# A change to a kernel

A Trainium2 kernel in raw Bass. Each change is traced through the code before it is run; then its result is given, and at the end why.

## The inputs

From the reference program:

~~~python
kernel_name = 'mk_flamingo_gated_d1_seqx_r4_9ecc74'
~~~

The reference program's inputs, by name, type and shape:

~~~text
x: float32 [16, 128, 512]
ctx_2048: float32 [16, 128, 512]
g_xattn: float32 [1]
g_ffn: float32 [1]
L0_xattn_Wq: float32 [128, 128]
L0_xattn_bq: float32 [128]
L0_xattn_Wk: float32 [128, 128]
L0_xattn_bk: float32 [128]
L0_xattn_Wv: float32 [128, 128]
L0_xattn_bv: float32 [128]
L0_xattn_Wo: float32 [128, 128]
L0_xattn_bo: float32 [128]
L0_ffn_gate_up_packed: int32 [2816, 64]
L0_ffn_gate_up_scales: float16 [4, 2816]
L0_ffn_down_packed: int32 [512, 176]
L0_ffn_down_scales: float16 [11, 512]
~~~

## The kernel

This version passes the check below. Parts that the changes do not touch are left out, as marked.

~~~python
from contextlib import ExitStack
import numpy as np
import concourse.bass as bass
from concourse import mybir
ALU = mybir.AluOpType
ACT = mybir.ActivationFunctionType
AXIS_X = mybir.AxisListType.X
F32 = mybir.dt.float32
F32R = mybir.dt.float32r
BF16 = mybir.dt.bfloat16
F16 = mybir.dt.float16
FP8E3 = mybir.dt.float8e3
U32 = mybir.dt.uint32
P = 128
B = 16
T = 512
HEADS = 8
KC = P // HEADS
ROT = KC // 2
KT = T // P
INNER = 1408
IT = INNER // P
GU = 2 * INNER // P
LN_EPS = 1e-5
RMS_EPS = 1e-6
SCORE_SCALE = KC ** -0.5
STACK = 64
PARTS = 3
MAX_ROW = P - 1
OFF = -200.0
QUAD = 4
GROUP = 4
GU_WORDS, DN_WORDS = GU * T // 8, KT * INNER // 8
WORDS = GU_WORDS + DN_WORDS
PIECES = (slice(0, GU_WORDS // 2), slice(GU_WORDS // 2, GU_WORDS), slice(GU_WORDS, WORDS))
UNITS = 4
RING = 3
TILES = HEADS * KT
PER_SLOT = TILES // (UNITS * QUAD)
HALF_LOADS = 10
SPLIT_STORES = 2
def score_tiles(unit, slot):
    ahead, n = (2, 0) if unit == UNITS - 1 else (1, unit + 1)
    first = (n * QUAD + slot) * PER_SLOT
    return ahead, list(range(first, first + PER_SLOT))
def bank_before(at, n):
    return at - (RING if n >= RING else TILES - max(m for m in range(TILES) if m % RING == n) + n)
def turn_of(b, p):
    return b // 2 if isinstance(b, int) else (b - p) // 2
def attend(nc, d, keep):
    with ExitStack() as ctx:
        sb = lambda name, shape, dt: ctx.enter_context(nc.sbuf_tensor(name, shape, dt))
        ps = lambda name, shape, dt: ctx.enter_context(nc.psum_tensor(name, shape, dt))
        sem = lambda name: ctx.enter_context(nc.semaphore(name))
        two = range(2)
# ... lines 56 to 66 left out
        stats = [sb(f"stats{p}", [P, 6], F32) for p in two]
        moments = [sb(f"moments{p}", [P, 2], F32) for p in two]
        rstd = [sb(f"rstd{p}", [P, 2], F32) for p in two]
        proj = [sb(f"proj{p}", [P, 2, T], F32) for p in two]
        swap = [sb(f"swap{p}", [P, T], F32) for p in two]
        split = [sb(f"split{p}", [P, 2, 2, T], F32R) for p in two]
        q_stack = [sb(f"q_stack{p}", [P, HEADS, T], F32R) for p in two]
        k_stack = [sb(f"k_stack{p}", [P, HEADS // 2, T], F32R) for p in two]
        v_ones = [sb(f"v_ones{p}", [P, KT, HEADS, 2 * KC], F32) for p in two]
        x_res = [sb(f"x_res{p}", [P, T], F32) for p in two]
        probs = [sb(f"probs{p}", [P, QUAD, 2, T], F32) for p in two]
        row_max = [sb(f"row_max{p}", [P, HEADS, KT], F32) for p in two]
        neg_max = [sb(f"neg_max{p}", [HEADS * KT, P], F32R) for p in two]
        sums_of = sb("pv_sb", [P, T], F32)
        scale_of = sb("scale_of", [P, T], F32)
        heads_out = sb("heads_out", [P, T], F32)
        quad_out1 = sb("quad_out1", [P, T], F32)
        other_rows = sb("other_rows", [P, 2], F32)
        attn = sb("attn", [P, T], F32)
        wo = sb("wo", [P, P], F32)
        bias_o, gate_bias = sb("bias_o", [P, 1], F32), sb("gate_bias", [P, 1], F32)
        gate_in = sb("gate_in", [P, 2], F32)
# ... lines 89 to 98 left out
        misc_ps = ps("misc_ps", [P, T], F32)
# ... lines 100 to 126 left out
        heads = sem("heads1")
        rests = sem("rests1")
        stored = [sem(f"stored{p}") for p in two]
        v_ready = sem("v_ready")
        half_in = [[sem(f"half_in{p}{h}") for h in two] for p in two]
        x_in = [sem(f"x_in{p}") for p in two]
        scored = sem("scored")
        maxed = sem("maxed")
        max_turned = sem("max_turned")
        max_neg = sem("max_neg")
        max_in = [sem(f"max_in{p}") for p in two]
        st_done = sem("st_done")
        expd = sem("expd")
        pv_done = sem("pv_done")
        pv_out = sem("pv_out")
        passed = sem("passed")
        sums_up = sem("sums_up")
        logs = sem("logs")
        inverses = sem("inverses")
        quad_up = sem("quad_up")
        quad_done = sem("quad_done")
        mixed = sem("mixed")
        attn_ok = sem("attn_ok")
        x_ok = sem("x_ok")
        x_stored = [sem(f"x_stored{p}") for p in two]
        v_cols = [slice(q * KC, (q + 1) * KC) for q in two]
        spread = [[(1 - q) * KC + i % KC for i in range(2 * KC)] for q in two]
        partner = [(i // ROT) * ROT + (i + ROT // 2) % ROT for i in range(32)]
        WEIGHTS, CONSTS, BLANKS = 16 * 3, 16 * 8, 4
        CONSTS_BIAS, CONSTS_ONES, CONSTS_ALL = 5, 7, 8
        half = IT // 2
        parts_of_values = [(vals, rows, part_of, piece, odd) for odd in two for vals, rows, part_of, piece in (
            (keep["gu_vals"], slice(0, half), IT, 0), (keep["gu_vals"], slice(half, IT), IT, 0),
            (keep["gu_vals"], slice(IT, IT + half), IT, 1), (keep["gu_vals"], slice(IT + half, GU), IT, 1),
            (keep["dn_vals"], slice(0, KT // 2), KT, 2), (keep["dn_vals"], slice(KT // 2, KT), KT, 2))]
        starting = lambda b, n: isinstance(b, int) and b < n
        with nc.Block() as block:
            def load_inputs(sp, b, p):
                sp.dma_start(xt[p][:], d["x"][bass.ds(b, 1)].rearrange("a p t -> (a p) t")).then_inc(loaded[p], 16)
                sp.dma_start(ct[p][:], d["ctx"][bass.ds(b, 1)].rearrange("a p t -> (a p) t")).then_inc(loaded[p], 16)
            def load_cv(sp, b):
                sp.dma_start(cv[:], d["ctx"][bass.ds(b, 1)].rearrange("a p t -> (a p) t")).then_inc(cv_in, 16)
            def store_split(sp, b, p):
                sp.wait_ge(rests, 2 * b + 2)
                for w in two:
                    rows = keep["qk_dram"][bass.ds(b, 1), :, :, w * ROT:(w + 1) * ROT].rearrange("a q h c s t -> (a q h) c (s t)")
                    sp.dma_start(rows, split[p][:, w].bitcast(F32).rearrange("p s t -> p (s t)")).then_inc(stored[p], 16)
            def load_half(sp, b, p, h):
                sp.wait_ge(stored[p], turn_of(b, p) * 16 * SPLIT_STORES + 16 * SPLIT_STORES)
                slots = slice(2 * h, 2 * h + 2)
                both = slice(0, 2 * KC)
                for stack, which, parts in ((q_stack, 0, ((0, 1, both), (2 * KC, 1, slice(0, 2 * KC, 2)))),
# ... lines 179 to 181 left out
                    for odd in two:
                        for row, step, take in parts:
                            n = len(range(2 * KC)[take])
                            at = STACK * odd + row
                            rows = stack[p][at:at + (n - 1) * step + 1:step, :, :].bitcast(F32)
                            if which == 0:
                                rows = rows.rearrange("c (j two) t -> c j two t", two=2)[:, :, odd, :]
                            sp.dma_start(rows[:, slots, :], src[odd, take, slots, :]).then_inc(half_in[p][h], 16)
            def load_max(sp, b, p):
                sp.wait_ge(max_neg, b + 1)
                sp.dma_start(q_stack[p][MAX_ROW:MAX_ROW + 1, :, :].bitcast(F32).rearrange("a h t -> a (h t)"),
                             neg_max[p][:].bitcast(F32)).then_inc(max_in[p], 16)
            def load_x(sp, b, p):
                sp.dma_start(x_res[p][:], d["x"][bass.ds(b, 1)].rearrange("a p t -> (a p) t")).then_inc(x_in[p], 16)
            def store_x(sp, b, p):
                sp.wait_ge(x_ok, b + 1)
                sp.dma_start(keep["x_dram"][bass.ds(b, 1)].rearrange("a p t -> (a p) t"), x_res[p][:]).then_inc(x_stored[p], 16)
            def sync_step(sp, b, p, left):
                if left and not starting(b, 1):
                    sp.wait_ge(st_done, b * TILES)
                    load_half(sp, b + 1, 1 - p, 1)
                if left:
                    sp.wait_ge(v_done, b + 1)
                    load_cv(sp, b + 1)
                if left >= 4:
                    sp.wait_ge(pass_done, b + 3)
                    load_inputs(sp, b + 4, p)
                if not starting(b, 2):
                    store_x(sp, b - 2, p)
                if left >= 2:
                    sp.wait_ge(st_done, b * TILES + TILES // 2)
                    load_half(sp, b + 2, p, 0)
                if left >= 3:
                    store_split(sp, b + 3, 1 - p)
                if not starting(b, 2):
                    sp.wait_ge(x_stored[p], turn_of(b, p) * 16)
                    load_x(sp, b, p)
                if left:
                    load_max(sp, b + 1, 1 - p)
            @block.sync
            def _(sp):
# ... lines 223 to 237 left out
                for n in range(2):
                    rows = slice(n * INNER, (n + 1) * INNER)
                    sp.dma_start(packed[:, PIECES[n]].rearrange("p (t w) -> p t w", t=IT),
                                 d["gate_up_packed"][rows, :].rearrange("(t p) w -> p t w", p=P)).then_inc(packed_in[n], 16)
                sp.dma_start(packed[:, PIECES[2]].rearrange("p (t w) -> p t w", t=KT),
                             d["down_packed"].rearrange("(t p) w -> p t w", p=P)).then_inc(packed_in[2], 16)
# ... lines 244 to 256 left out
                for b in two:
                    sync_step(sp, b, b, B - 1 - b)
                with sp.Fori(1, B // 2 - 2) as i:
                    for p in two:
                        sync_step(sp, i * 2 + p, p, 4)
                for b in range(B - 4, B):
                    sync_step(sp, b, b % 2, B - 1 - b)
                for b in (B - 2, B - 1):
                    store_x(sp, b, b % 2)
                for p in two:
                    sp.wait_ge(x_stored[p], 16 * (B // 2))
            def project_rot(pe, n, p, out):
                pe.wait_ge(normed, n + 1)
                pe.wait_ge(loaded[p], turn_of(n, p) * 32 + 32)
                for rows, w, x in ((halves[0], wq, xn), (halves[1], wk, ct)):
                    last = nc.tensor.matmul(out[rows], w[:, halves[0]], x[p][:], start=True, stop=True)
                last.then_inc(rot_done, 1)
            def project_pass(pe, n, p, out):
                for rows, w, x in ((halves[0], wq, xn), (halves[1], wk, ct)):
                    last = nc.tensor.matmul(out[rows], w[:, halves[1]], x[p][:], start=True, stop=True)
                last.then_inc(pass_done, 1)
            def project_v(pe, b):
                pe.wait_ge(cv_in, b * 16 + 16)
                for k in range(KT):
                    last = nc.tensor.matmul(misc_ps[:, k * P:(k + 1) * P], cv[:, k * P:(k + 1) * P], wv[:], start=True, stop=True)
                last.then_inc(v_done, 1)
            def score(pe, b, p, tiles):
                rows = slice(0, MAX_ROW)
                for n in tiles:
                    head, qt = n // KT, n % KT
                    at = b * TILES + n
                    if n % (TILES // 2) == 0:
                        pe.wait_ge(half_in[p][n // (TILES // 2)], turn_of(b, p) * 16 * HALF_LOADS + 16 * HALF_LOADS)
                    if not (starting(b, 1) and n < RING):
                        pe.wait_ge(maxed, bank_before(at, n) + 1)
                    nc.tensor.matmul(s_ps[n % RING][:], q_stack[p][rows, head, qt * P:(qt + 1) * P],
                                     k_stack[p][rows, head // 2, :], start=True, stop=True).then_inc(scored, 1)
            def turn_max(pe, b, p):
                pe.wait_ge(maxed, b * TILES + TILES)
                pe.wait_ge(v_ready, b + 1)
                nc.tensor.transpose(misc_ps[0:HEADS * KT, 0:P], row_max[p][:].rearrange("p h k -> p (h k)"),
                                    keep["ident"][:]).then_inc(max_turned, 1)
# ... lines 299 to 313 left out
            def mix(pe, b):
                pe.wait_ge(quad_done, b * 2 + 2)
                nc.tensor.matmul(misc_ps[:], wo[:], heads_out[:], start=True, stop=True).then_inc(mixed, 1)
            def misc_free(pe, b):
                if starting(b, 2):
                    pe.wait_ge(max_neg, b + 1)
                else:
                    pe.wait_ge(attn_ok, b - 1)
            def tensor_step(pe, b, p, left):
                for unit in range(UNITS):
                    for slot in range(QUAD):
                        ahead, tiles = score_tiles(unit, slot)
                        if ahead > left:
                            tiles = []
                        score(pe, b + ahead, (p + ahead) % 2, tiles[:1])
                        if unit == 0 and slot == 0:
                            pe.wait_ge(max_in[p], turn_of(b, p) * 16 + 16)
                        head = (unit // 2) * QUAD + slot
                        for k in range(2):
                            n = 2 * (unit * QUAD + slot) + k
                            if not (starting(b, 1) and n < RING):
                                pe.wait_ge(expd, bank_before(b * TILES + n, n) + 1)
                            kt = 2 * (unit % 2) + k
                            nc.tensor.matmul(st_ps[n % RING][:], k_stack[p][:, head // 2, kt * P:(kt + 1) * P],
                                             q_stack[p][:, head, :], start=True, stop=True).then_inc(st_done, 1)
                        score(pe, b + ahead, (p + ahead) % 2, tiles[1:])
                        if unit == UNITS - 1 and slot == 0 and left:
# ... lines 341 to 357 left out
                        if unit == 3 and slot == 2 and not starting(b, 1):
                            if left:
                                pe.wait_ge(max_neg, b + 2)
                            else:
                                misc_free(pe, b)
                            mix(pe, b - 1)
            @block.tensor
            def _(pe):
# ... lines 366 to 373 left out
                pe.wait_ge(scales_f32, 2)
                nc.tensor.transpose(pv_ps[:, 0:KT * GU], gu_sc32[:], keep["ident"][0:KT * GU, 0:KT * GU]).then_inc(scales_t, 1)
                nc.tensor.transpose(pv_ps[:, KT * GU:KT * GU + IT * KT], dn_sc32[:],
                                    keep["ident"][0:IT * KT, 0:IT * KT]).then_inc(scales_t, 1)
# ... lines 378 to 393 left out
            def inverse_dev(act, n, p):
                act.wait_ge(stat, n * 2 + 2)
                nc.scalar.activation(rstd[p][:, 0:1], moments[p][:, 1:2], ACT.Ln, bias=eps[:]).then_inc(var_log, 1)
                act.wait_ge(var_log, n + 1)
                nc.scalar.activation(rstd[p][:, 1:2], rstd[p][:, 0:1], ACT.Exp, scale=-0.5).then_inc(dev, 1)
            def bias_rot(act, n, p, rot_ps):
                act.wait_ge(rot_done, n + 1)
                nc.scalar.activation(proj[p][:, 0], rot_ps, ACT.Identity, bias=bias[:, 0:1], scale=scale[:]).then_inc(biased, 1)
            def bias_pass(act, n, p, pass_ps):
                act.wait_ge(pass_done, n + 1)
                if not starting(n, 2):
                    act.wait_ge(rests, n * 2 - 3)
                nc.scalar.activation(proj[p][:, 1], pass_ps, ACT.Identity, bias=bias[:, 1:2], scale=scale[:]).then_inc(biased, 1)
            def head_pass(act, n, p, pass_ps):
                if not starting(n, 2):
                    act.wait_ge(stored[p], turn_of(n, p) * 16 * SPLIT_STORES)
                nc.scalar.activation(split[p][:, 1, 0], pass_ps, ACT.Identity, bias=bias[:, 1:2], scale=scale[:]).then_inc(heads, 1)
            def head_rot(act, n, p):
                act.wait_ge(rotated, n + 1)
                nc.scalar.activation(split[p][:, 0, 0], swap[p][:], ACT.Copy).then_inc(heads, 1)
            def quad_out(act, b, quad):
                act.wait_ge(pv_done, b * UNITS + 2 * quad + 2)
                if not (starting(b, 1) and quad == 0):
                    act.wait_ge(quad_done, b * 2 + quad)
                nc.scalar.activation(sums_of[:], pv_ps[:], ACT.Copy).then_inc(pv_out, 1)
            def quad_inverse(act, b, quad):
                act.wait_ge(sums_up, b * 2 + quad + 1)
                nc.scalar.activation(scale_of[:], scale_of[:], ACT.Ln).then_inc(logs, 1)
                act.wait_ge(logs, b * 2 + quad + 1)
                nc.scalar.activation(scale_of[:], scale_of[:], ACT.Exp, bias=other_rows[:, quad:quad + 1], scale=-1.0).then_inc(inverses, 1)
            def gate(act, b):
                act.wait_ge(mixed, b + 1)
                if not starting(b, 1):
                    act.wait_ge(x_ok, b)
                nc.scalar.activation(attn[:], misc_ps[:], ACT.Identity, bias=gate_bias[:], scale=keep["gates"][:, 0:1]).then_inc(attn_ok, 1)
# ... lines 429 to 486 left out
            def statistics(dve, n, p):
                dve.wait_ge(loaded[p], turn_of(n, p) * 32 + 32)
                nc.vector.bn_stats(stats[p][:], xt[p][:]).then_inc(stat, 1)
                dve.wait_ge(stat, n * 2 + 1)
                dve.sem_inc(passed, 1)
                nc.vector.bn_aggr(moments[p][:], stats[p][:]).then_inc(stat, 1)
            def normalise(dve, n, p):
                dve.wait_ge(dev, n + 1)
                if not starting(n, 2):
                    dve.wait_ge(pass_done, n - 1)
                nc.vector.tensor_scalar(xn[p][:], xt[p][:], moments[p][:, 0:1], rstd[p][:, 1:2], ALU.subtract,
                                        ALU.mult).then_inc(normed, 1)
            def find_partners(dve, n, p):
                dve.wait_ge(biased, n * 2 + 1)
                if not starting(n, 2):
                    dve.wait_ge(rests, n * 2 - 2)
                dve.sem_inc(passed, 1)
                nc.vector.stream_shuffle(swap[p][:], proj[p][:, 0], partner).then_inc(swapped, 1)
            def take_v(dve, b, p):
                dve.wait_ge(v_done, b + 1)
                if not starting(b, 2):
                    dve.wait_ge(pv_done, b * UNITS - UNITS)
                for q in two:
                    quad = slice(q * QUAD, (q + 1) * QUAD)
                    last = nc.vector.tensor_tensor(
                        v_ones[p][:, :, quad, v_cols[q]], misc_ps[:].rearrange("p (k h c) -> p k h c", k=KT, c=KC)[:, :, quad, :],
                        bias_v[:].rearrange("p (h c) -> p h c", c=KC)[:, quad, :].unsqueeze(1).to_broadcast([P, KT, QUAD, KC]),
                        ALU.add)
                last.then_inc(v_ready, 1)
            def maxima(dve, b, p, tiles):
                for n in tiles:
                    head, qt = n // KT, n % KT
                    dve.wait_ge(scored, b * TILES + n + 1)
                    if n == 0 and not starting(b, 2):
                        dve.wait_ge(max_turned, b - 1)
                    nc.vector.tensor_reduce(row_max[p][:, head, qt:qt + 1], s_ps[n % RING][:], AXIS_X,
                                            ALU.max).then_inc(maxed, 1)
            def negate(dve, b, p):
                dve.wait_ge(max_turned, b + 1)
                if not starting(b, 2):
                    dve.wait_ge(max_in[p], turn_of(b, p) * 16)
                nc.vector.tensor_scalar(neg_max[p][:], misc_ps[0:HEADS * KT, 0:P], -1.0, None, ALU.mult).then_inc(max_neg, 1)
            def quad_sums(dve, b, quad):
                dve.wait_ge(pv_out, b * 2 + quad + 1)
                dve.sem_inc(passed, 1)
                nc.vector.stream_shuffle(scale_of[:], sums_of[:], spread[quad]).then_inc(sums_up, 1)
            def nibble_values(dve, n):
                vals, rows, part_of, piece, odd = parts_of_values[n]
                by = (part_a, part_b)[odd][:, PIECES[piece]].bitcast(FP8E3).rearrange("p (t c) -> p t c", t=part_of)
                first = rows.start - (IT if piece == 1 else 0)
                nc.vector.tensor_copy(vals[:, rows, odd, :], by[:, first:first + rows.stop - rows.start, :]).then_inc(vals_ok, 1)
            def vector_step(dve, b, p, left):
                for unit in range(UNITS):
# ... lines 540 to 559 left out
            def _(dve):
# ... lines 561 to 566 left out
                for column in two:
                    nc.vector.tensor_scalar(bias[:, column:column + 1], bias[:, column:column + 1], scale[:], None,
                                            ALU.mult).then_inc(consts, 1)
                for p in two:
                    nc.vector.memset(v_ones[p][:], 1.0).then_inc(consts, 1)
# ... lines 572 to 583 left out
                dve.wait_ge(gated, 1)
                nc.vector.tensor_tensor(gate_bias[:], bias_o[:], keep["gates"][:, 0:1], ALU.mult).then_inc(consts, 1)
                for n, w in enumerate(PIECES):
                    dve.wait_ge(packed_in[n], 16)
# ... lines 588 to 594 left out
                    nc.vector.tensor_tensor(part_a[:, w], part_a[:, w], sign[:, w], ALU.bitwise_or).then_inc(bits, 1)
                    nc.vector.tensor_scalar(packed[:, w], packed[:, w], 0x80808080, None, ALU.bitwise_and).then_inc(bits, 1)
                    dve.wait_ge(bits, 6 * n + 5)
                    nc.vector.tensor_tensor(part_b[:, w], part_b[:, w], packed[:, w], ALU.bitwise_or).then_inc(bits, 1)
                dve.wait_ge(scales_t, 2)
                nc.vector.tensor_copy(keep["gu_sc"][:].rearrange("p g t -> p (g t)"), pv_ps[:, 0:KT * GU]).then_inc(scales_ok, 1)
                nc.vector.tensor_copy(keep["dn_sc"][:].rearrange("p g t -> p (g t)"), pv_ps[:, KT * GU:KT * GU + IT * KT]).then_inc(scales_ok, 1)
                maxima(dve, 0, 0, range(TILES))
                negate(dve, 0, 0)
# ... lines 604 to 612 left out
            def rotate(pool, n, p):
                pool.wait_ge(swapped, n + 1)
                nc.gpsimd.tensor_tensor(proj[p][:, 0], proj[p][:, 0], cos[:], ALU.mult).then_inc(cosine, 1)
                nc.gpsimd.tensor_tensor(swap[p][:], swap[p][:], sin[:], ALU.mult).then_inc(sine, 1)
                pool.wait_ge(cosine, n + 1)
                pool.wait_ge(sine, n + 1)
                nc.gpsimd.tensor_tensor(swap[p][:], swap[p][:], proj[p][:, 0], ALU.add).then_inc(rotated, 1)
            def rest_pass(pool, n, p):
                pool.wait_ge(heads, n * 2 + 1)
                nc.gpsimd.tensor_tensor(split[p][:, 1, 1], proj[p][:, 1], split[p][:, 1, 0].bitcast(F32),
                                        ALU.subtract).then_inc(rests, 1)
            def rest_rot(pool, n, p):
                pool.wait_ge(heads, n * 2 + 2)
                nc.gpsimd.tensor_tensor(split[p][:, 0, 1], swap[p][:], split[p][:, 0, 0].bitcast(F32),
                                        ALU.subtract).then_inc(rests, 1)
            def quad_scale(pool, b, quad):
                pool.wait_ge(inverses, b * 2 + quad + 1)
                if quad == 0:
                    if not starting(b, 1):
                        pool.wait_ge(mixed, b)
                    nc.gpsimd.tensor_tensor(heads_out[:], sums_of[:], scale_of[:], ALU.mult).then_inc(quad_done, 1)
                else:
                    nc.gpsimd.tensor_tensor(quad_out1[:], sums_of[:], scale_of[:], ALU.mult).then_inc(quad_up, 1)
                    pool.wait_ge(quad_up, b + 1)
                    pool.wait_ge(quad_done, b * 2 + 1)
                    nc.gpsimd.tensor_tensor(heads_out[:], heads_out[:], quad_out1[:], ALU.add).then_inc(quad_done, 1)
            def residual(pool, b, p):
                pool.wait_ge(x_in[p], turn_of(b, p) * 16 + 16)
                pool.wait_ge(attn_ok, b + 1)
                nc.gpsimd.tensor_tensor(x_res[p][:], x_res[p][:], attn[:], ALU.add).then_inc(x_ok, 1)
            def pool_step(pool, b, p, left):
                if not starting(b, 2):
                    residual(pool, b - 2, p)
                if left >= 3:
                    rotate(pool, b + 3, 1 - p)
                    rest_pass(pool, b + 3, 1 - p)
                if not starting(b, 1):
                    quad_scale(pool, b - 1, 1)
                if left >= 3:
                    rest_rot(pool, b + 3, 1 - p)
                quad_scale(pool, b, 0)
            @block.gpsimd
            def _(pool):
                for tile in q_stack:
                    nc.gpsimd.memset(tile[:].bitcast(F32), 0.0).then_inc(blank, 1)
                for tile in k_stack:
                    nc.gpsimd.memset(tile[:].bitcast(F32), 1.0).then_inc(blank, 1)
                pool.wait_ge(const_in, CONSTS)
                for n in range(3):
# ... lines 662 to 674 left out
AHEAD = 4
TILES_W = GU + KT * -(-IT // KT)
def feed_forward(nc, d, keep):
    with ExitStack() as ctx:
        sb = lambda name, shape, dt: ctx.enter_context(nc.sbuf_tensor(name, shape, dt))
        ps = lambda name, shape, dt: ctx.enter_context(nc.psum_tensor(name, shape, dt))
        sem = lambda name: ctx.enter_context(nc.semaphore(name))
        two = range(2)
        groups = B // GROUP
        ORDER = [k for bank in ((IT - 2) % 2, (IT - 1) % 2) for k in (2 * bank, 2 * bank + 1)]
        xg = [sb(f"xg{p}", [P, GROUP, T], F32) for p in two]
# ... lines 686 to 693 left out
        silu = [sb(f"silu{p}", [P, T], F32) for p in two]
        hidden = [sb(f"hidden{p}", [P, T], F32) for p in two]
# ... lines 696 to 699 left out
        y_out = sb("y_out", [P, GROUP, T], F32)
# ... lines 701 to 709 left out
        heads = sem("heads3")
        rests = sem("rests3")
        gu_done = sem("gu_done")
        silu_ok = sem("silu_ok")
        hid_ok = sem("hid_ok")
        h_heads = sem("h_heads")
        h_rests = sem("h_rests")
        h_bf16s = sem("h_bf16s")
        down = sem("down")
        squared = sem("squared")
        rooted = sem("rooted")
        scaled = sem("scaled3")
        y_ok = sem("y_ok")
        stored = sem("stored3")
        gu_vals, dn_vals, gu_sc, dn_sc = (keep[n] for n in ("gu_vals", "dn_vals", "gu_sc", "dn_sc"))
        wtile = silu + hidden
        wt_ps = [y_ps[:, p, :].rearrange("p (k o) -> p k o", o=P) for p in range(AHEAD)]
        w_scaled = [sem("w_scaled_dve"), sem("w_scaled_pool")]
        w_turned = sem("w_turned")
        w_heads = sem("w_heads")
        w_rests = sem("w_rests")
        chunks = [(t, g0, min(KT, IT - g0)) for t in range(KT) for g0 in range(0, IT, KT)]
        LOOPED = GU // AHEAD
        STATS, LN, TURN = (LOOPED - 1) * AHEAD, LOOPED * AHEAD, GU + 2
        def source(t):
            if isinstance(t, int) and t >= GU:
                row, g0, n = chunks[t - GU]
                return n, [dn_vals[:, row, o, g0 * 64:(g0 + n) * 64] for o in range(2)], dn_sc[:, g0:g0 + n, row]
            return (KT, [gu_vals[:, bass.ds(t, 1), o, :].rearrange("p a c -> p (a c)") for o in range(2)],
                    gu_sc[:, :, bass.ds(t, 1)].rearrange("p g a -> p (g a)"))
        def place(kind, t):
            if isinstance(t, int) and t >= GU:
                row, g0, n = chunks[t - GU]
                return keep["dn_" + kind][:, g0:g0 + n, row * P:(row + 1) * P]
            return keep["gu_" + kind][:, :, bass.ds(t * P, P)]
        def scale_tile(tensor_tensor, t, p):
            n, vals, scales = source(t)
            for odd in range(2):
                out = wtile[p][:, 0:n * P].rearrange("p (g c two) -> p g c two", g=n, two=2)[:, :, :, odd]
                last = tensor_tensor(out, vals[odd].rearrange("p (g c) -> p g c", g=n),
                                     scales.unsqueeze(2).to_broadcast([P, n, P // 2]), ALU.mult)
            last.then_inc(w_scaled[0 if p == 0 else 1], 1)
        with nc.Block() as block:
            @block.sync
            def _(sp):
                def load(g, p):
                    sp.dma_start(xg[p][:], keep["x_dram"][bass.ds(g * GROUP, GROUP)].rearrange("j p t -> p j t")).then_inc(xg_in[p], 16)
                def store(g):
                    sp.wait_ge(y_ok, g * GROUP + GROUP)
                    sp.dma_start(d["out"][bass.ds(g * GROUP, GROUP)].rearrange("j p t -> p j t"), y_out[:]).then_inc(stored, 16)
                for p in two:
                    load(p, p)
                with sp.Fori(0, groups // 2 - 1) as i:
                    for p in two:
                        g = i * 2 + p
                        store(g)
                        load(g + 2, p)
                for p in two:
                    store(groups - 2 + p)
                sp.wait_ge(stored, 16 * groups)
            def weight_rest(dve, t, p):
                dve.wait_ge(w_heads, t + 1)
                nc.vector.tensor_tensor(place("rest", t), wt_ps[p][:, 0:source(t)[0], :], place("head", t).bitcast(F32),
                                        ALU.subtract).then_inc(w_rests, 1)
                if p == 0 and not (isinstance(t, int) and t + AHEAD >= TILES_W):
                    scale_tile(nc.vector.tensor_tensor, t + AHEAD, p)
            def statistics(dve, g, i, p):
                dve.wait_ge(xg_in[p], i * 16 + 16)
                for j in range(GROUP):
                    nc.vector.bn_stats(stats[:, j, :], xg[p][:, j, :]).then_inc(stat, 1)
                for j in range(GROUP):
                    dve.wait_ge(stat, g * 8 + j + 1)
                    nc.vector.bn_aggr(moments[:, j, :], stats[:, j, :]).then_inc(stat, 1)
            def normalise(dve, g, p):
                dve.wait_ge(dev, g + 1)
                nc.vector.reciprocal(rstd[:, 1, :], rstd[:, 0, :]).then_inc(inv, 1)
                dve.wait_ge(inv, g + 1)
                for j in range(GROUP):
                    nc.vector.tensor_scalar(xn[:, j, :], xg[p][:, j, :], moments[:, j, 0:1], rstd[:, 1, j:j + 1],
                                            ALU.subtract, ALU.mult).then_inc(normed, 1)
            def input_rests(dve, g, part):
                for n in (2 * part, 2 * part + 1):
                    k = ORDER[n]
                    dve.wait_ge(heads, g * 8 + 2 * n + 2)
                    nc.vector.tensor_tensor(x_rest[:, k], gu_ps[k // 2][:, k % 2], x_head[:, k].bitcast(F32),
                                            ALU.subtract).then_inc(rests, 1)
            def vector_group(dve, i, p, last):
                g = i * 2 + p
                for t in range(IT):
                    at = g * IT + t
                    dve.wait_ge(silu_ok, at + 1)
                    if not (isinstance(g, int) and g == 0 and t < 2):
                        dve.wait_ge(h_bf16s, at - 1)
                    nc.vector.tensor_tensor(hidden[t % 2][:], gu_ps[t % 2][:, 1], silu[t % 2][:], ALU.mult).then_inc(hid_ok, 1)
                    dve.wait_ge(h_heads, at + 1)
                    nc.vector.tensor_tensor(h_rest[t % 2][:], hidden[t % 2][:], h_head[t % 2][:].bitcast(F32),
                                            ALU.subtract).then_inc(h_rests, 1)
                    if t == IT // 2 and not last:
                        statistics(dve, g + 1, i + p, 1 - p)
# ... lines 809 to 815 left out
                dve.wait_ge(scaled, g * 2 + 1)
                nc.vector.tensor_scalar(rms[:, 2, :], rms[:, 2, :], keep["gates"][:, 1:2], None, ALU.mult).then_inc(scaled, 1)
                dve.wait_ge(scaled, g * 2 + 2)
                for j in range(GROUP):
                    nc.vector.scalar_tensor_tensor(y_out[:, j, :], y_ps[:, j, :], rms[:, 2, j:j + 1], xg[p][:, j, :],
                                                   ALU.mult, ALU.add).then_inc(y_ok, 1)
            @block.vector
            def _(dve):
# ... lines 824 to 846 left out
            def weight_head(act, t, p):
                act.wait_ge(w_turned, t + 1)
                nc.scalar.activation(place("head", t), wt_ps[p][:, 0:source(t)[0], :], ACT.Copy).then_inc(w_heads, 1)
            @block.gpsimd
            def _(pool):
                def step(t, p):
                    if not (isinstance(t, int) and t < AHEAD):
                        pool.wait_ge(w_turned, t - AHEAD + 1)
                    scale_tile(nc.gpsimd.tensor_tensor, t, p)
                for p in range(1, AHEAD):
# ... lines 857 to 863 left out
            def deviations(act, g):
                act.wait_ge(stat, g * 8 + 8)
                nc.scalar.activation(rstd[:, 0, :], moments[:, :, 1], ACT.Sqrt, bias=eps[:, 0:1]).then_inc(dev, 1)
            def input_heads(act, g, part):
                for n in (2 * part, 2 * part + 1):
                    k = ORDER[n]
                    act.wait_ge(turned, g * KT + n + 1)
                    nc.scalar.activation(x_head[:, k], gu_ps[k // 2][:, k % 2], ACT.Copy).then_inc(heads, 1)
                    nc.scalar.activation(x_bf16[:, k], gu_ps[k // 2][:, k % 2], ACT.Copy).then_inc(heads, 1)
            def scalar_group(act, g, last):
                for t in range(IT):
                    at = g * IT + t
                    act.wait_ge(gu_done, at + 1)
                    nc.scalar.activation(silu[t % 2][:], gu_ps[t % 2][:, 0], ACT.Silu).then_inc(silu_ok, 1)
                    if t == IT - 1 and not last:
                        input_heads(act, g + 1, 0)
                    act.wait_ge(hid_ok, at + 1)
                    if not (isinstance(g, int) and g == 0 and t < 2):
                        act.wait_ge(down, at - 1)
                    nc.scalar.activation(h_head[t % 2][:], hidden[t % 2][:], ACT.Copy).then_inc(h_heads, 1)
                    nc.scalar.activation(h_bf16[t % 2][:], hidden[t % 2][:], ACT.Copy).then_inc(h_bf16s, 1)
                    if t == IT // 2 and not last:
                        deviations(act, g + 1)
                if not last:
                    input_heads(act, g + 1, 1)
                act.wait_ge(down, g * IT + IT)
                if not (isinstance(g, int) and g == 0):
                    act.wait_ge(stored, g * 16)
                for j in range(GROUP):
                    nc.scalar.activation(y_out[:, j], y_ps[:, j, :], ACT.Square, accum_out=rms[:, 0, j:j + 1]).then_inc(squared, 1)
                act.wait_ge(squared, g * GROUP + GROUP)
                nc.scalar.activation(rms[:, 1, :], rms[:, 0, :], ACT.Sqrt, bias=eps[:, 1:2], scale=1.0 / T).then_inc(rooted, 1)
            @block.scalar
            def _(act):
                with act.Fori(0, LOOPED) as i:
                    for p in range(AHEAD):
                        weight_head(act, i * AHEAD + p, p)
                for t in range(LOOPED * AHEAD, TILES_W):
                    if t == LN:
# ... lines 903 to 911 left out
                scalar_group(act, groups - 1, True)
            def turn_weight(pe, t, p):
                rounds = t // AHEAD if isinstance(t, int) else (t - p) // AHEAD
                pe.wait_ge(w_scaled[0 if p == 0 else 1], rounds + 1 if p == 0 else rounds * (AHEAD - 1) + p)
                if not (isinstance(t, int) and t < AHEAD):
                    pe.wait_ge(w_rests, t - AHEAD + 1)
                for k in range(source(t)[0]):
                    last = nc.tensor.transpose(wt_ps[p][:, k, :], wtile[p][:, k * P:(k + 1) * P], keep["ident"][:])
                last.then_inc(w_turned, 1)
            def gate_up(pe, g, t):
                at = g * IT + t
                if t == 0:
                    pe.wait_ge(heads, g * 8 + 8)
                    pe.wait_ge(rests, g * 4 + 4)
                elif t > 1:
                    pe.wait_ge(hid_ok, at - 1)
                for half, col in ((0, t * P), (1, INNER + t * P)):
                    for k in range(KT):
                        head = keep["gu_head"][:, k, col:col + P]
                        nc.tensor.matmul(gu_ps[t % 2][:, half], head, x_head[:, k], start=(k == 0), stop=False)
                        nc.tensor.matmul(gu_ps[t % 2][:, half], head, x_rest[:, k], start=False, stop=False)
                    for k in range(KT):
                        last = nc.tensor.matmul(gu_ps[t % 2][:, half], keep["gu_rest"][:, k, col:col + P], x_bf16[:, k],
                                                start=False, stop=(k == KT - 1))
                last.then_inc(gu_done, 1)
            def project_down(pe, g, t, first):
                at = g * IT + t
                pe.wait_ge(h_heads, at + 1)
                pe.wait_ge(h_rests, at + 1)
                pe.wait_ge(h_bf16s, at + 1)
                if t == 0 and not first:
                    pe.wait_ge(y_ok, g * GROUP)
                for j in range(GROUP):
                    cols = slice(j * P, (j + 1) * P)
                    for n, (h, w) in enumerate(((h_head, "dn_head"), (h_rest, "dn_head"), (h_bf16, "dn_rest"))):
                        last = nc.tensor.matmul(y_ps[:, j, :], h[t % 2][:, cols], keep[w][:, t, :],
                                                start=(t == 0 and n == 0), stop=(t == IT - 1 and n == 2))
                last.then_inc(down, 1)
            def turn_inputs(pe, g, part):
                if part == 0:
                    pe.wait_ge(normed, g * GROUP + GROUP)
                for k in ORDER[2 * part:2 * part + 2]:
                    for j in range(GROUP):
                        last = nc.tensor.transpose(gu_ps[k // 2][:, k % 2, j * P:(j + 1) * P], xn[:, j, k * P:(k + 1) * P],
                                                   keep["ident"][:])
                    last.then_inc(turned, 1)
            def tensor_group(pe, g, first, last):
                for t in range(IT):
                    gate_up(pe, g, t)
                    if t == IT - 1 and not last:
                        pe.wait_ge(hid_ok, g * IT + IT - 1)
                        turn_inputs(pe, g + 1, 0)
                    if t:
                        project_down(pe, g, t - 1, first)
                if not last:
                    pe.wait_ge(hid_ok, g * IT + IT)
                    turn_inputs(pe, g + 1, 1)
                project_down(pe, g, IT - 1, first)
            @block.tensor
            def _(pe):
                for p in range(AHEAD):
                    turn_weight(pe, p, p)
                with pe.Fori(1, LOOPED) as i:
                    for p in range(AHEAD):
                        turn_weight(pe, i * AHEAD + p, p)
                for t in range(LOOPED * AHEAD, TILES_W):
                    if t == TURN:
                        for part in two:
                            turn_inputs(pe, 0, part)
                    turn_weight(pe, t, t % AHEAD)
                pe.wait_ge(w_rests, TILES_W)
                tensor_group(pe, 0, True, False)
                with pe.Fori(1, groups - 1) as g:
                    tensor_group(pe, g, False, False)
                tensor_group(pe, groups - 1, False, True)
def build(nc, d):
    with ExitStack() as ctx:
        sb = lambda name, shape, dt: ctx.enter_context(nc.sbuf_tensor(name, shape, dt))
        keep = {
            "ident": sb("ident", [P, P], F32),
            "gu_vals": sb("gu_vals", [P, GU, 2, T // 2], BF16),
            "dn_vals": sb("dn_vals", [P, KT, 2, INNER // 2], BF16),
            "gu_sc": sb("gu_sc", [P, KT, GU], F32),
            "dn_sc": sb("dn_sc", [P, IT, KT], F32),
            "gates": sb("gates", [P, 2], F32),
            "qk_dram": nc.dram_tensor("qk_scratch", [B, 2, HEADS, KC, 2, T], F32).ap(),
            "x_dram": nc.dram_tensor("x_scratch", [B, P, T], F32).ap(),
        }
        attend(nc, d, keep)
        keep.update({
            "gu_head": sb("gu_head", [P, KT, 2 * INNER], F32R),
            "gu_rest": sb("gu_rest", [P, KT, 2 * INNER], BF16),
            "dn_head": sb("dn_head", [P, IT, T], F32R),
            "dn_rest": sb("dn_rest", [P, IT, T], BF16),
        })
        feed_forward(nc, d, keep)
def kernel(**inputs):
# ... lines 1009 to 1019 left out
    arrays = {
# ... lines 1021 to 1026 left out
        "cos": np.tile(cos, (2 * HEADS, 1)).astype(np.float32), "sin": np.tile(sin, (2 * HEADS, 1)).astype(np.float32),
# ... lines 1028 to 1030 left out
    d = {name: nc.dram_tensor(name + "_dram", v.shape, mybir.dt.from_np(v.dtype), kind="ExternalInput").ap()
         for name, v in arrays.items()}
    d["out"] = nc.dram_tensor("out_dram", (B, P, T), F32, kind="ExternalOutput").ap()
# ... lines 1034 to 1037 left out
~~~

## The check

Each version is built for the chip and then run in the instruction-level simulator with its race detector on. The run must end, and the outputs must be finite and agree with the reference within bounds. A version can fail by a data race, a semaphore race, a deadlock, NaN or inf, wrong values, a read of memory that it has not written, or a refusal by the build. The simulator fills memory that was never written with NaN and refuses most reads of bytes that still belong to an earlier tile. The race detector takes semaphore waits and drains, with what follows from them, as order. Queue order serves between TensorE's matmuls and transposes, except in the row-tile case below; on another engine it does not order a compute instruction's write after an earlier compute instruction's read, whatever the distance. It also counts as data races, when nothing orders them, two engines on one PSUM bank and 32-partition quadrant, reads included; two matmuls from different row tiles of one tiling mode into one bank and quadrant; and two Pool instructions in which different Q7 cores both read or both write the same 16 partitions, the cores being counted from each operand's start partition. A wait on an engine's compute instruction covers its earlier compute instructions. Most reads of SBUF or PSUM bytes last written under another tensor's name are refused, padding included.

## Change 1, to the kernel above

~~~diff
--- before.py
+++ after.py
@@ -26,7 +26,7 @@
 SCORE_SCALE = KC ** -0.5
 STACK = 64
 PARTS = 3
-MAX_ROW = P - 1
+MAX_ROWS = 2
 OFF = -200.0
 QUAD = 4
 GROUP = 4
@@ -76,7 +76,7 @@
         x_res = [sb(f"x_res{p}", [P, T], F32) for p in two]
         probs = [sb(f"probs{p}", [P, QUAD, 2, T], F32) for p in two]
         row_max = [sb(f"row_max{p}", [P, HEADS, KT], F32) for p in two]
-        neg_max = [sb(f"neg_max{p}", [HEADS * KT, P], F32R) for p in two]
+        neg_max = [sb(f"neg_max{p}", [HEADS * KT, MAX_ROWS, P], F32R) for p in two]
         sums_of = sb("pv_sb", [P, T], F32)
         scale_of = sb("scale_of", [P, T], F32)
         heads_out = sb("heads_out", [P, T], F32)
@@ -133,6 +133,7 @@
         scored = sem("scored")
         maxed = sem("maxed")
         max_turned = sem("max_turned")
+        max_head = sem("max_head")
         max_neg = sem("max_neg")
         max_in = [sem(f"max_in{p}") for p in two]
         st_done = sem("st_done")
@@ -148,7 +149,7 @@
         mixed = sem("mixed")
         attn_ok = sem("attn_ok")
         x_ok = sem("x_ok")
-        x_stored = [sem(f"x_stored{p}") for p in two]
+        x_stored = keep["x_stored"]
         v_cols = [slice(q * KC, (q + 1) * KC) for q in two]
         spread = [[(1 - q) * KC + i % KC for i in range(2 * KC)] for q in two]
         partner = [(i // ROT) * ROT + (i + ROT // 2) % ROT for i in range(32)]
@@ -189,7 +190,7 @@
                             sp.dma_start(rows[:, slots, :], src[odd, take, slots, :]).then_inc(half_in[p][h], 16)
             def load_max(sp, b, p):
                 sp.wait_ge(max_neg, b + 1)
-                sp.dma_start(q_stack[p][MAX_ROW:MAX_ROW + 1, :, :].bitcast(F32).rearrange("a h t -> a (h t)"),
+                sp.dma_start(q_stack[p][P - MAX_ROWS:P, :, :].bitcast(F32).rearrange("r h (k t) -> (h k) r t", k=KT),
                              neg_max[p][:].bitcast(F32)).then_inc(max_in[p], 16)
             def load_x(sp, b, p):
                 sp.dma_start(x_res[p][:], d["x"][bass.ds(b, 1)].rearrange("a p t -> (a p) t")).then_inc(x_in[p], 16)
@@ -263,8 +264,6 @@
                     sync_step(sp, b, b % 2, B - 1 - b)
                 for b in (B - 2, B - 1):
                     store_x(sp, b, b % 2)
-                for p in two:
-                    sp.wait_ge(x_stored[p], 16 * (B // 2))
             def project_rot(pe, n, p, out):
                 pe.wait_ge(normed, n + 1)
                 pe.wait_ge(loaded[p], turn_of(n, p) * 32 + 32)
@@ -281,7 +280,7 @@
                     last = nc.tensor.matmul(misc_ps[:, k * P:(k + 1) * P], cv[:, k * P:(k + 1) * P], wv[:], start=True, stop=True)
                 last.then_inc(v_done, 1)
             def score(pe, b, p, tiles):
-                rows = slice(0, MAX_ROW)
+                rows = slice(0, P - MAX_ROWS)
                 for n in tiles:
                     head, qt = n // KT, n % KT
                     at = b * TILES + n
@@ -525,7 +524,11 @@
                 dve.wait_ge(max_turned, b + 1)
                 if not starting(b, 2):
                     dve.wait_ge(max_in[p], turn_of(b, p) * 16)
-                nc.vector.tensor_scalar(neg_max[p][:], misc_ps[0:HEADS * KT, 0:P], -1.0, None, ALU.mult).then_inc(max_neg, 1)
+                head, rest = neg_max[p][:, 0, :], neg_max[p][:, 1, :]
+                nc.vector.tensor_scalar(head, misc_ps[0:HEADS * KT, 0:P], -1.0, None, ALU.mult).then_inc(max_head, 1)
+                dve.wait_ge(max_head, b + 1)
+                nc.vector.scalar_tensor_tensor(rest, misc_ps[0:HEADS * KT, 0:P], -1.0, head.bitcast(F32), ALU.mult,
+                                               ALU.subtract).then_inc(max_neg, 1)
             def quad_sums(dve, b, quad):
                 dve.wait_ge(pv_out, b * 2 + quad + 1)
                 dve.sem_inc(passed, 1)
@@ -716,13 +719,14 @@
         h_rests = sem("h_rests")
         h_bf16s = sem("h_bf16s")
         down = sem("down")
+        y_done = sem("y_done")
         squared = sem("squared")
         rooted = sem("rooted")
         scaled = sem("scaled3")
         y_ok = sem("y_ok")
         stored = sem("stored3")
         gu_vals, dn_vals, gu_sc, dn_sc = (keep[n] for n in ("gu_vals", "dn_vals", "gu_sc", "dn_sc"))
-        wtile = silu + hidden
+        wtile = [xg[1][:, j, :] for j in range(AHEAD)]
         wt_ps = [y_ps[:, p, :].rearrange("p (k o) -> p k o", o=P) for p in range(AHEAD)]
         w_scaled = [sem("w_scaled_dve"), sem("w_scaled_pool")]
         w_turned = sem("w_turned")
@@ -730,7 +734,7 @@
         w_rests = sem("w_rests")
         chunks = [(t, g0, min(KT, IT - g0)) for t in range(KT) for g0 in range(0, IT, KT)]
         LOOPED = GU // AHEAD
-        STATS, LN, TURN = (LOOPED - 1) * AHEAD, LOOPED * AHEAD, GU + 2
+        STATS, LN, TURN, BEHIND = (LOOPED - 1) * AHEAD, LOOPED * AHEAD, GU, GU + 6
         def source(t):
             if isinstance(t, int) and t >= GU:
                 row, g0, n = chunks[t - GU]
@@ -755,10 +759,14 @@
                 def load(g, p):
                     sp.dma_start(xg[p][:], keep["x_dram"][bass.ds(g * GROUP, GROUP)].rearrange("j p t -> p j t")).then_inc(xg_in[p], 16)
                 def store(g):
-                    sp.wait_ge(y_ok, g * GROUP + GROUP)
-                    sp.dma_start(d["out"][bass.ds(g * GROUP, GROUP)].rearrange("j p t -> p j t"), y_out[:]).then_inc(stored, 16)
-                for p in two:
-                    load(p, p)
+                    for j in range(GROUP):
+                        sp.wait_ge(y_ok, g * GROUP + j + 1)
+                        sp.dma_start(d["out"][bass.ds(g * GROUP + j, 1)].rearrange("a p t -> (a p) t"), y_out[:, j]).then_inc(stored, 16)
+                load(0, 0)
+                for stored_p in keep["x_stored"]:
+                    sp.wait_ge(stored_p, 16 * (B // 2))
+                sp.wait_ge(w_turned, TILES_W)
+                load(1, 1)
                 with sp.Fori(0, groups // 2 - 1) as i:
                     for p in two:
                         g = i * 2 + p
@@ -766,7 +774,7 @@
                         load(g + 2, p)
                 for p in two:
                     store(groups - 2 + p)
-                sp.wait_ge(stored, 16 * groups)
+                sp.wait_ge(stored, 16 * B)
             def weight_rest(dve, t, p):
                 dve.wait_ge(w_heads, t + 1)
                 nc.vector.tensor_tensor(place("rest", t), wt_ps[p][:, 0:source(t)[0], :], place("head", t).bitcast(F32),
@@ -886,10 +894,13 @@
                         deviations(act, g + 1)
                 if not last:
                     input_heads(act, g + 1, 1)
-                act.wait_ge(down, g * IT + IT)
                 if not (isinstance(g, int) and g == 0):
-                    act.wait_ge(stored, g * 16)
+                    act.wait_ge(stored, g * 16 * GROUP)
                 for j in range(GROUP):
+                    if j < GROUP - 1:
+                        act.wait_ge(y_done, g * (GROUP - 1) + j + 1)
+                    else:
+                        act.wait_ge(down, g * IT + IT)
                     nc.scalar.activation(y_out[:, j], y_ps[:, j, :], ACT.Square, accum_out=rms[:, 0, j:j + 1]).then_inc(squared, 1)
                 act.wait_ge(squared, g * GROUP + GROUP)
                 nc.scalar.activation(rms[:, 1, :], rms[:, 0, :], ACT.Sqrt, bias=eps[:, 1:2], scale=1.0 / T).then_inc(rooted, 1)
@@ -946,6 +957,8 @@
                     for n, (h, w) in enumerate(((h_head, "dn_head"), (h_rest, "dn_head"), (h_bf16, "dn_rest"))):
                         last = nc.tensor.matmul(y_ps[:, j, :], h[t % 2][:, cols], keep[w][:, t, :],
                                                 start=(t == 0 and n == 0), stop=(t == IT - 1 and n == 2))
+                    if t == IT - 1 and j < GROUP - 1:
+                        last.then_inc(y_done, 1)
                 last.then_inc(down, 1)
             def turn_inputs(pe, g, part):
                 if part == 0:
@@ -958,6 +971,11 @@
             def tensor_group(pe, g, first, last):
                 for t in range(IT):
                     gate_up(pe, g, t)
+                    if first and t == 0:
+                        for tile in range(BEHIND, TILES_W):
+                            turn_weight(pe, tile, tile % AHEAD)
+                    if first and t == 1:
+                        pe.wait_ge(w_rests, TILES_W)
                     if t == IT - 1 and not last:
                         pe.wait_ge(hid_ok, g * IT + IT - 1)
                         turn_inputs(pe, g + 1, 0)
@@ -974,12 +992,12 @@
                 with pe.Fori(1, LOOPED) as i:
                     for p in range(AHEAD):
                         turn_weight(pe, i * AHEAD + p, p)
-                for t in range(LOOPED * AHEAD, TILES_W):
+                for t in range(LOOPED * AHEAD, BEHIND):
                     if t == TURN:
                         for part in two:
                             turn_inputs(pe, 0, part)
                     turn_weight(pe, t, t % AHEAD)
-                pe.wait_ge(w_rests, TILES_W)
+                pe.wait_ge(w_rests, GU)
                 tensor_group(pe, 0, True, False)
                 with pe.Fori(1, groups - 1) as g:
                     tensor_group(pe, g, False, False)
@@ -993,6 +1011,7 @@
             "dn_vals": sb("dn_vals", [P, KT, 2, INNER // 2], BF16),
             "gu_sc": sb("gu_sc", [P, KT, GU], F32),
             "dn_sc": sb("dn_sc", [P, IT, KT], F32),
+            "x_stored": [ctx.enter_context(nc.semaphore(f"x_stored{p}")) for p in range(2)],
             "gates": sb("gates", [P, 2], F32),
             "qk_dram": nc.dram_tensor("qk_scratch", [B, 2, HEADS, KC, 2, T], F32).ap(),
             "x_dram": nc.dram_tensor("x_scratch", [B, P, T], F32).ap(),
~~~

### Trace

1. Hunks, in order.
- `MAX_ROW = P - 1` becomes `MAX_ROWS = 2`.
- `neg_max[p]` becomes [32, 2, 128] F32R, 1024 B per partition instead of 512.
- New semaphore `max_head`.
- `x_stored` comes from `keep`, created in `build`.
- `load_max` writes rows 126 and 127 of `q_stack[p]` through `"r h (k t) -> (h k) r t"`.
- The closing `x_stored` waits of `attend` are removed.
- `score` contracts rows 0 to 125.
- `negate` writes a head and a rest.
- New semaphore `y_done`.
- `wtile` becomes four slices of `xg[1]`; `TURN` goes 24 to 22; `BEHIND` = 28.
- Stores go out per batch. `load(1, 1)` follows the `x_stored` and `w_turned` waits.
- Scalar squares go per `j`; PE increments `y_done`.
- Tiles 28 to 33 are turned inside group 0, and the `w_rests` wait is split.

2. `negate`. Head = round(-m) from misc_ps partitions 0-31. Rest = (-m) - head, through `scalar_tensor_tensor` with one PSUM and one SBUF input, which is legal for VectorE. Outputs are 4-byte in SBUF. The head read follows `dve.wait_ge(max_head, b + 1)`: 1 for b=0, 16 for b=15, with one increment per call. `max_neg` sits on the second instruction, so PE's reuse of misc_ps and the DMA both come after both reads. The WAR on `neg_max[p]` is closed by `dve.wait_ge(max_in[p], turn_of(b, p) * 16)`.

3. Are rows 126 and 127 meaningful? `k_stack` is memset to 1.0 and `q_stack` to 0.0. Each 64-row half takes parts starting at rows 0 and 32, where 32 + 16 ends at 48; the odd half therefore ends at row 111 for the printed q parts. The k parts are left out. Row 126 would hold 0 times 1 in the old score, so narrowing to 126 rows changes nothing. In the second matmul it would add the head times 1, as intended.

4. Address of the `load_max` destination. `q_stack[p]` has a row of 8*512 = 4096 elements. After the rearrangement the destination is [[128, 32], [4096, 2], [1, 128]] from partition 126. Dim 0 steps 128 elements inside a row, and the second dim steps one partition. Can a DMA do that? The Trainium skill's DMA rules say that an SBUF-side pattern whose non-leading dim steps whole partitions builds but mis-addresses: the partition comes from dim 0 only, and later steps run on inside that row. The exemption is a destination walked through a shape register, and nothing printed shows one. Under that rule the r=1 half goes 16384 B further along the same partition. From `q_stack[0]` that is the next tensor, `q_stack[1]`, whose row is read by another batch; row 127 would not receive the rest. The source [32, 2, 128] is ordinary. Whether the simulator applies the rule or walks the flat address cannot be read here, so this stays an open fault.

5. The removed `x_stored` waits. Which stores are outstanding? Step b issues `store_x(b - 2)` and then waits `x_stored[p]` at turn*16. At b=14 the wait is 7*16=112, with the stores of 0, 2, ..., 12 issued; b=15 does the same for odd ones. Batches 0 to 13 have landed. Then `store_x` runs for 14 and 15, with no completion wait left in `attend`. `load(0, 0)` reads batches 0 to 3, already landed on the same SP, so the DRAM side is safe. `load(1, 1)` and later loads follow `sp.wait_ge(stored_p, 16 * (B // 2))` = 128, so batches 14 and 15 are ordered too.

6. The other end of those stores is SBUF `x_res[0]` and `x_res[1]`. Both belong to `attend`'s ExitStack and are released before `feed_forward` allocates. Which new tensor takes the bytes? Relative to the end of the first `keep` tensors, the late ones take 45056 + 22528 + 22528 + 11264 = 101376 B, then `xg[0]` to 109568 and `xg[1]` to 117760. In `attend`, the printed tensors before `x_res` sum to 8192 + 4096 + 16384 + 32768 + 16384 + 8192 = 86016 B plus small statistics. Lines 56 to 66 are left out, but if `xt`, `ct`, `xn`, `cv`, the tables and projection weights stand there, they add about 20 KB. `x_res` then falls near 106 KB, under `xg[0]` and the start of `xg[1]`. The exact offset is not provable; a lower one would fall under weight tensors, also written in this phase.

7. Does anything order the early writes there after the stores? `load(0, 0)` is issued by SP before its `x_stored` waits. DVE and Pool write `wtile` in `xg[1]` at once: `scale_tile` waits on nothing that leads to `x_stored`. The weight heads and rests also precede it. An engine barrier at the block's end would order the issue of these SP stores, not their completion; the skill gives only the completion semaphore as order. The read of `x_res` and the overwrite are therefore unordered unless the block's exit waits for DMAs, which is not shown.

8. `wtile` on `xg[1]` against its real load: `sp.wait_ge(w_turned, TILES_W)` = 34 comes after the last transpose reads the slices. Group 0 uses `xg[0]`; `statistics` for group 1 comes at t=5 and waits `xg_in`. Slices are [128, 512], and n*P ≤ 512 fits.

9. PE order. Tiles 20 to 27, with `turn_inputs` before 22, then `w_rests` ≥ 22, so all gate and up weights are ready. `gate_up(0, 0)` waits heads 8, rests 4. Tiles 28 to 33 need `w_rests` 25 to 30. At t=1 the wait at 34 stands before `project_down(0)` overwrites y_ps. ACT and DVE placement around `TURN` is left out (lines 903-911, 824-846); if input heads sit near tile 22 there is no cycle.

10. Tail. `y_done` reaches 3 per group; ACT waits g*3 + j + 1, and `down` for j=3. Each `y_ps[:, j]` is one 2 KiB bank, so ACT on bank j avoids PE on j+1. `stored` is 64 per group: ACT waits 64g, the end waits 256. Group g's stores need `y_ok` of g, so they cannot fill the earlier wait early.

11. Weighing. The semaphore counts hold and the numerical change is sound. Two faults remain: the released `x_res` bytes overwritten while two stores may be reading them, and a destination pattern stepping partitions in a later dim. The second, if modelled, also lands on another tensor's bytes without order. The likeliest first report is a data race.

Verdict before the run: it fails with a data race (chance of passing: 30 in 100).

### Result

The version was refused by the build.

~~~text
AssertionError: Cannot rearrange SBTensorHandle or PSumTensorHandle across different partitions
  line 1019, in build: attend(nc, d, keep)
  line 222, in attend: @block.sync
  line 257, in _: load_max(sp, 0, 0)
  line 193, in load_max: sp.dma_start(q_stack[p][P - MAX_ROWS:P, :, :].bitcast(F32).rearrange("r h (k t) -> (h k) r t", k=KT),
~~~

## Trying a fix

Step 4 found this pattern. The message names line 193: `"r h (k t) -> (h k) r t"` moves rows 126 and 127 behind a free dimension. Each row needs its own DMA, so both `max_in` waits must count 32 per turn instead of 16.

~~~diff
--- before.py
+++ after.py
@@ -191,6 +191,8 @@
             def load_max(sp, b, p):
                 sp.wait_ge(max_neg, b + 1)
-                sp.dma_start(q_stack[p][P - MAX_ROWS:P, :, :].bitcast(F32).rearrange("r h (k t) -> (h k) r t", k=KT),
-                             neg_max[p][:].bitcast(F32)).then_inc(max_in[p], 16)
+                for r in range(MAX_ROWS):
+                    at = P - MAX_ROWS + r
+                    sp.dma_start(q_stack[p][at:at + 1, :, :].bitcast(F32).rearrange("a h t -> a (h t)"),
+                                 neg_max[p][:, r, :].bitcast(F32)).then_inc(max_in[p], 16)
             def load_x(sp, b, p):
                 sp.dma_start(x_res[p][:], d["x"][bass.ds(b, 1)].rearrange("a p t -> (a p) t")).then_inc(x_in[p], 16)
@@ -327,5 +329,5 @@
                         score(pe, b + ahead, (p + ahead) % 2, tiles[:1])
                         if unit == 0 and slot == 0:
-                            pe.wait_ge(max_in[p], turn_of(b, p) * 16 + 16)
+                            pe.wait_ge(max_in[p], turn_of(b, p) * 16 * MAX_ROWS + 16 * MAX_ROWS)
                         head = (unit // 2) * QUAD + slot
                         for k in range(2):
@@ -524,5 +526,5 @@
                 dve.wait_ge(max_turned, b + 1)
                 if not starting(b, 2):
-                    dve.wait_ge(max_in[p], turn_of(b, p) * 16)
+                    dve.wait_ge(max_in[p], turn_of(b, p) * 16 * MAX_ROWS)
                 head, rest = neg_max[p][:, 0, :], neg_max[p][:, 1, :]
                 nc.vector.tensor_scalar(head, misc_ps[0:HEADS * KT, 0:P], -1.0, None, ALU.mult).then_inc(max_head, 1)
~~~

Each destination is again one partition of 4096 elements, the form that passed before, and each source is 32 by 128. PE and DVE wait for both rows, with a final count of 256. The next turn's increments follow DVE's wait for the full earlier count. The main risk is the fault of step 7: the last two stores may still read `x_res` while the second phase writes those bytes. Chance of passing: 52 in 100.

The patched version read memory that it had not written, or went out of bounds.

~~~text
RuntimeError: Attempt to read data for sbuf tensor x_res1 (id: 47) accessed memory that's potentially conflicting with
  - xg1 (line 684, 
~~~

### A second try, on top of the first

The refused rearrangement is gone, so the first cause held; the run now shows the fault of step 7. The message, cut after line 684, reports a read of `x_res1` on bytes that now belong to `xg1`. The last `store_x` of `attend`, for batch 15, reads `x_res[1]`. The change removed the waits for `x_stored[p]` at 128, so SP leaves the block with that DMA in flight and `attend` releases the tensor. `wtile`, now slices of `xg[1]`, is then written with no wait on `x_stored`; the wait in the second phase guards only `load(1, 1)`. The store for batch 15 must complete before the second phase's `wtile` writes reach the bytes of `x_res[1]`. Keeping both tensors alive would cost 4096 bytes per partition in a second phase likely nearly full, so the deleted waits return at the end of `attend`.

~~~diff
--- before.py
+++ after.py
@@ -267,4 +267,6 @@
                 for b in (B - 2, B - 1):
                     store_x(sp, b, b % 2)
+                for p in two:
+                    sp.wait_ge(x_stored[p], 16 * (B // 2))
             def project_rot(pe, n, p, out):
                 pe.wait_ge(normed, n + 1)
~~~

Each parity has 8 stores, so `x_stored` reaches exactly 128, and SP passes only when both final reads are complete. The waits were in the passing kernel and depend on nothing from the second phase, so they cannot deadlock; the later waits for 128 pass at once. No space is added. What remains is whether the moved weight turns, `y_done` or the per-batch stores hide another fault; steps 8 to 10 found none. Chance of passing: 84 in 100.

The patched version passed the check.

The runs confirm both faults; the patched version was not run on a chip. It cures them, giving up the overlap of the last two stores with the second phase. "guards only `load(1, 1)`" is false: SP's waits precede every later load and store too. The second phase being "likely nearly full" rests on left-out lines. The later `x_stored` waits are now redundant.

## Why change 1 failed

Two rules decide the case. By the builder's message, a `rearrange` of an SBUF tensor may not mix its partitions with other dimensions. The Trainium skill's DMA rules agree in substance: the partition comes from dim 0 alone. Before the change a single row went through `"a h t -> a (h t)"`, with the partition letter alone in front.

The second rule is that an engine's compute instruction may write released bytes only once every DMA that reads them is known to have completed, and the skill names the completion semaphore as that order. The closing `x_stored` waits of `attend` supplied it.

On a chip. The build refuses this version, so no program exists and nothing reaches a chip.

The trace in hindsight. Step 4 reached the right line and the right property, "the second dim steps one partition". It then took for granted that the builder would accept the view, from the skill's words that such a pattern "Builds and runs but mis-addresses". For this `rearrange` the library refused it. The printed string was enough to ask the question, since `r` leads on the left and follows `(h k)` on the right.

Steps 6 and 7 were right about the second fault, although they placed the bytes from guessed sizes: once the build went through, the simulator stopped on `x_res1` and `xg1`. Step 11 ranked it as the likely first report, but anything the build rejects is met first. It appeared as a memory conflict, not as the data race of the verdict. With the patch, the semaphore counts of steps 9 and 10 passed as well.

To carry over. When an edit widens an SBUF slice from one partition to several, check in every `rearrange` on it that the partition letter still stands alone in first place. If it does not, weigh a build refusal before any race. When an edit moves a completion wait past the point where a tensor is released, ask what else the wait protected: here the DRAM side stayed ordered and the SBUF source did not.
